# Start-up of the attention and FFN kernel: packed setup loads, placement of the semaphore offsets, and the first batch's gate-weight transpose

A Trainium2 kernel in raw Bass, reviewed for correctness before it was run.

## The reference

~~~python
import numpy as np
import jax
import jax.numpy as jnp
def _softmax(x, axis=-1):
    return jax.nn.softmax(x, axis=axis)
def _gelu(x):
    return jax.nn.gelu(x, approximate=True)
def _silu(x):
    return jax.nn.silu(x)
def _sigmoid(x):
    return jax.nn.sigmoid(x)
def _layernorm(x, axis=-1, eps=1e-05):
    m = jnp.mean(x, axis=axis, keepdims=True)
    v = jnp.var(x, axis=axis, keepdims=True)
    return (x - m) / jnp.sqrt(v + eps)
def _scatter_add(tgt, idx, src, axis=0):
    return tgt.at[idx].add(src)
def _segment_sum(src, seg, n):
    return jax.ops.segment_sum(src, seg, n)
kernel_name = 'mk_seq_preln_d1_jaxref_r8_322291'
def setup_inputs(seed: int=0):
    np.random.seed(seed)
    _w = jnp.asarray
    def _L0_attn_setup():
        import jax, jax.numpy as jnp
        import numpy as np
        D_MODEL = 128
        NUM_HEADS = 16
        D_K = D_MODEL // NUM_HEADS
        MAX_LEN = 128
        BATCH = 8
        SEQ = 128
        key = jax.random.key(seed)
        ks = jax.random.split(key, 12)
        s = 0.02
        inp = {'x': jax.random.normal(ks[0], (BATCH, SEQ, D_MODEL), dtype=jnp.float32), 'Wq': jax.random.normal(ks[1], (D_MODEL, D_MODEL), dtype=jnp.float32) * s, 'bq': jnp.zeros((D_MODEL,), dtype=jnp.float32), 'Wk': jax.random.normal(ks[2], (D_MODEL, D_MODEL), dtype=jnp.float32) * s, 'bk': jnp.zeros((D_MODEL,), dtype=jnp.float32), 'Wv': jax.random.normal(ks[3], (D_MODEL, D_MODEL), dtype=jnp.float32) * s, 'bv': jnp.zeros((D_MODEL,), dtype=jnp.float32), 'Wo': jax.random.normal(ks[4], (D_MODEL, D_MODEL), dtype=jnp.float32) * s, 'bo': jnp.zeros((D_MODEL,), dtype=jnp.float32), 'relative_k': jax.random.normal(ks[5], (2 * MAX_LEN - 1, D_K), dtype=jnp.float32), 'relative_v': jax.random.normal(ks[6], (2 * MAX_LEN - 1, D_K), dtype=jnp.float32)}
        return inp
    _L0_attn_in = _L0_attn_setup()
    def _L0_ffn_setup():
        import jax, jax.numpy as jnp
        import numpy as np
        TOP_K = 2
        def gelu(x):
            return jax.nn.gelu(x, approximate=False)
        key = jax.random.key(seed)
        ks = jax.random.split(key, 6)
        B, L, D, H, E, S = (4, 256, 128, 256, 8, 2)
        sd = 0.02
        return {'x': jax.random.normal(ks[0], (B, L, D), dtype=jnp.float32), 'router_w': jax.random.normal(ks[1], (D, E), dtype=jnp.float32) * sd, 'router_b': jnp.zeros((E,), dtype=jnp.float32), 'w1': jax.random.normal(ks[2], (E, D, H), dtype=jnp.float32) * sd, 'b1': jnp.zeros((E, H), dtype=jnp.float32), 'w2': jax.random.normal(ks[3], (E, H, D), dtype=jnp.float32) * sd, 'b2': jnp.zeros((E, D), dtype=jnp.float32), 'sw1': jax.random.normal(ks[4], (S, D, H), dtype=jnp.float32) * sd, 'sb1': jnp.zeros((S, H), dtype=jnp.float32), 'sw2': jax.random.normal(ks[5], (S, H, D), dtype=jnp.float32) * sd, 'sb2': jnp.zeros((S, D), dtype=jnp.float32)}
    _L0_ffn_in = _L0_ffn_setup()
    _d = {'L0_attn_x': _L0_attn_in['x'], 'L0_attn_Wq': _L0_attn_in['Wq'], 'L0_attn_bq': _L0_attn_in['bq'], 'L0_attn_Wk': _L0_attn_in['Wk'], 'L0_attn_bk': _L0_attn_in['bk'], 'L0_attn_Wv': _L0_attn_in['Wv'], 'L0_attn_bv': _L0_attn_in['bv'], 'L0_attn_Wo': _L0_attn_in['Wo'], 'L0_attn_bo': _L0_attn_in['bo'], 'L0_attn_relative_k': _L0_attn_in['relative_k'], 'L0_attn_relative_v': _L0_attn_in['relative_v'], 'L0_ffn_router_w': _L0_ffn_in['router_w'], 'L0_ffn_router_b': _L0_ffn_in['router_b'], 'L0_ffn_w1': _L0_ffn_in['w1'], 'L0_ffn_b1': _L0_ffn_in['b1'], 'L0_ffn_w2': _L0_ffn_in['w2'], 'L0_ffn_b2': _L0_ffn_in['b2'], 'L0_ffn_sw1': _L0_ffn_in['sw1'], 'L0_ffn_sb1': _L0_ffn_in['sb1'], 'L0_ffn_sw2': _L0_ffn_in['sw2'], 'L0_ffn_sb2': _L0_ffn_in['sb2']}
    _x0 = _d['L0_attn_x']
    _d['L0_attn_x'] = jax.random.normal(jax.random.fold_in(jax.random.key(seed), 1), (16, 512, 128), dtype=_x0.dtype)
    del _x0
    return _d
def reference(L0_attn_x, L0_attn_Wq, L0_attn_bq, L0_attn_Wk, L0_attn_bk, L0_attn_Wv, L0_attn_bv, L0_attn_Wo, L0_attn_bo, L0_attn_relative_k, L0_attn_relative_v, L0_ffn_router_w, L0_ffn_router_b, L0_ffn_w1, L0_ffn_b1, L0_ffn_w2, L0_ffn_b2, L0_ffn_sw1, L0_ffn_sb1, L0_ffn_sw2, L0_ffn_sb2):
    def _L0_attn_ref(x, Wq, bq, Wk, bk, Wv, bv, Wo, bo, relative_k, relative_v):
        import jax, jax.numpy as jnp
        import numpy as np
        D_MODEL = 128
        NUM_HEADS = 16
        D_K = D_MODEL // NUM_HEADS
        MAX_LEN = 128
        BATCH = 8
        SEQ = 128
        B, L, D = x.shape
        H, dk = (NUM_HEADS, D_K)
        Q = (x @ Wq.T + bq).reshape(B, L, H, dk).transpose(0, 2, 1, 3)
        K = (x @ Wk.T + bk).reshape(B, L, H, dk).transpose(0, 2, 1, 3)
        V = (x @ Wv.T + bv).reshape(B, L, H, dk).transpose(0, 2, 1, 3)
        rel_pos = jnp.arange(L)[None, :] - jnp.arange(L)[:, None] + (MAX_LEN - 1)
        rel_k = relative_k[rel_pos]
        rel_v = relative_v[rel_pos]
        scale = 1.0 / np.sqrt(dk).astype(np.float32)
        scores = jnp.einsum('bhld,bhrd->bhlr', Q, K) * scale
        scores = scores + jnp.einsum('bhld,lrd->bhlr', Q, rel_k)
        attn = jax.nn.softmax(scores, axis=-1)
        out = jnp.einsum('bhlr,bhrd->bhld', attn, V)
        out = out + jnp.einsum('bhlr,lrd->bhld', attn, rel_v)
        out = out.transpose(0, 2, 1, 3).reshape(B, L, D)
        return out @ Wo.T + bo
    def _L0_ffn_ref(x, router_w, router_b, w1, b1, w2, b2, sw1, sb1, sw2, sb2):
        import jax, jax.numpy as jnp
        import numpy as np
        TOP_K = 2
        def gelu(x):
            return jax.nn.gelu(x, approximate=False)
        B, L, D = x.shape
        E = router_b.shape[0]
        S = sw1.shape[0]
        xf = x.reshape(-1, D)
        sh = gelu(jnp.einsum('nd,sdh->snh', xf, sw1) + sb1[:, None, :])
        shared_out = (jnp.einsum('snh,shd->nd', sh, sw2) + sb2.sum(0)) / S
        gates = xf @ router_w + router_b
        topv, topi = jax.lax.top_k(gates, TOP_K)
        probs = jax.nn.softmax(topv, axis=-1)
        comb = jnp.einsum('nke,nk->ne', jax.nn.one_hot(topi, E, dtype=xf.dtype), probs)
        h = gelu(jnp.einsum('nd,edh->enh', xf, w1) + b1[:, None, :])
        y = jnp.einsum('enh,ehd->end', h, w2) + b2[:, None, :]
        moe_out = jnp.einsum('ne,end->nd', comb, y)
        return (shared_out + moe_out).reshape(B, L, D)
    x = L0_attn_x
    x = x + _L0_attn_ref(_layernorm(x, axis=-1), L0_attn_Wq, L0_attn_bq, L0_attn_Wk, L0_attn_bk, L0_attn_Wv, L0_attn_bv, L0_attn_Wo, L0_attn_bo, L0_attn_relative_k, L0_attn_relative_v)
    x = x + _L0_ffn_ref(_layernorm(x, axis=-1), L0_ffn_router_w, L0_ffn_router_b, L0_ffn_w1, L0_ffn_b1, L0_ffn_w2, L0_ffn_b2, L0_ffn_sw1, L0_ffn_sb1, L0_ffn_sw2, L0_ffn_sb2)
    return x
_drawn_inputs = setup_inputs
def setup_inputs(seed=0):
    import zlib
    import numpy as np
    out = dict(_drawn_inputs(seed))
    spreads = {'L0_attn_bq': (0.0, 0.703),
     'L0_attn_bk': (0.0, 0.8),
     'L0_attn_bv': (0.0, 0.358),
     'L0_attn_bo': (0.0, 0.1),
     'L0_ffn_router_b': (0.0, 0.1),
     'L0_ffn_b1': (0.0, 0.688),
     'L0_ffn_b2': (0.0, 0.1),
     'L0_ffn_sb1': (0.0, 0.689),
     'L0_ffn_sb2': (0.0, 0.1)}
    factors = {'L0_attn_Wk': 8.0, 'L0_attn_Wv': 8.0}
    for name, (base, spread) in spreads.items():
        noise = np.random.default_rng([zlib.crc32(name.encode()), seed]).standard_normal(out[name].shape)
        drawn = base * np.exp(spread * noise) if base else spread * noise
        out[name] = jnp.asarray(drawn.astype(out[name].dtype))
    for name, factor in factors.items():
        out[name] = (out[name] * factor).astype(out[name].dtype)
    return out
~~~

## The kernel before

This version passed the check below.

Parts that the change does not touch are left out, as marked.

~~~python
import math
from contextlib import ExitStack
import numpy as np
import concourse.bass as bass
from concourse import mybir
F32 = mybir.dt.float32
F16 = mybir.dt.float16
U32 = mybir.dt.uint32
U8 = mybir.dt.uint8
ALU = mybir.AluOpType
ACT = mybir.ActivationFunctionType
AX_X = mybir.AxisListType.X
P = 128
B, L, D = 16, 512, 128
H, DK = 16, 8
MAX_LEN = 128
NE, NS, HID = 8, 2, 256
EXPERTS = NS + NE
LN_EPS = 1e-5
SCALE = float(np.float32(1.0) / np.sqrt(DK).astype(np.float32))
PAIRS = B // 2
TOK = 2 * L
QT = 4
QUADS = 8
ROWS = QT * QUADS
STEPS = L // ROWS
RT = L // P
TILES = STEPS * QUADS
REL_K = 3 * QT * DK
WIN = L + ROWS - QT
RK_COLS = 2 * L - QT
RV_COLS = (L - ROWS) + L
NT = B * L // P
TPB = L // P
S_BANKS = 4
GROUPS = L // P
GROUP_STEPS = P // ROWS
FAR = 2
FAR_COLS = (RT - FAR) * P
KEYS = L + FAR_COLS
NEAR_GROUP = RT - FAR
START = 1
W_SCALE = 64.0
LOOK = 2
SLOTS = 4
LAG = 2
ACT_EVAC = (0, 1, 2, 4, 5, 6)
DVE_EVAC = (3, 7)
M4, M16, IOTA, M8 = 0, 4, 20, 28
IDENT = 36
CONSTS = IDENT + P
def attention_ffn(nc, x, wq_t, wk_t, wv_t, wo_t, bq, bk, bv, bo, rk_win, rv_win, rk_last, rv_last, rw, rb, w1, w2, b2,
                  sw1, sw2, sb2, b1_cols, consts, rel_scratch, out):
    with ExitStack() as ctx:
        def sb(name, shape, dt=F32):
            return ctx.enter_context(nc.sbuf_tensor(name, shape, dt))
        def sem(name):
            return ctx.enter_context(nc.semaphore(name))
        ps = ctx.enter_context(nc.psum_tensor("ps", [P, 8, 512], F32))
        x_pair = sb("x_pair", [P, 8, D])
        x_batch = x_pair[:, 0:TPB, :]
        attn_t = sb("attn_t", [P, B * L])
        const = sb("const", [P, CONSTS])
        m4, iota8, ident = const[:, M4:M4 + 4], const[:, IOTA:IOTA + NE], const[:, IDENT:IDENT + P]
        mask16h = sb("mask16h", [P, H], F16)
        mask8h = sb("mask8h", [P, DK], F16)
        mask4h = sb("mask4h", [P, QT, DK], F16)
        identh = sb("identh", [P, P], F16)
        wq_s, wk_s, wv_s, wo_s = (sb(n, [P, D]) for n in ("wq_s", "wk_s", "wv_s", "wo_s"))
        bq_col, bk_col, bks_col = (sb(n, [P, 1]) for n in ("bq_col", "bk_col", "bks_col"))
        rk_last_col, bk_far_col = (sb(n, [P, 1]) for n in ("rk_last_col", "bk_far_col"))
        rv_last_row = sb("rv_last_row", [P, D])
        bq_row, bv_row, bo_row = (sb(n, [P, D]) for n in ("bq_row", "bv_row", "bo_row"))
        rk_split = sb("rk_split", [REL_K, RK_COLS], F16)
        rw_s = sb("rw_s", [P, NE])
        rb_row = sb("rb_row", [P, NE])
        w1_s = sb("w1_s", [P, EXPERTS, HID])
        w2_s = sb("w2_s", [P, EXPERTS, 2, D])
        w1_h, w1_l = (sb(n, [P, EXPERTS, HID], F16) for n in ("w1_h", "w1_l"))
        w2_h, w2_l = (sb(n, [P, EXPERTS, 2, D], F16) for n in ("w2_h", "w2_l"))
        b1_s = sb("b1_s", [P, EXPERTS, 2])
        b2_s = sb("b2_s", [EXPERTS, D])
        half_pow = sb("half_pow", [P, 8])
        e_const = sb("e_const", [P, TPB])
        settled = sb("settled", [P, 1])
        stats = sb("stats", [P, 8, 6])
        mv = sb("mv", [P, 8, 2])
        var_eps = sb("var_eps", [P, 8])
        rstd = sb("rstd", [P, 8])
        xn = sb("xn", [P, 8, D])
        xn_t = sb("xn_t", [P, TOK])
        q_hi, q_lo = (sb(n, [P, TOK], F16) for n in ("q_hi", "q_lo"))
        k_hi, k_lo = (sb(n, [P, 2, KEYS], F16) for n in ("k_hi", "k_lo"))
        q_twice = sb("q_twice", [P, 2, TOK], F16)
        k_both = sb("k_both", [P, 2, 2, KEYS], F16)
        v_s = sb("v_s", [P, 8, D])
        v_far = sb("v_far", [P, 2, RT - FAR, D])
        q_nat = sb("q_nat", [P, 2, QT, D])
        q_split = sb("q_split", [P, 2, H, 3, QT, DK], F16)
        q_rel = sb("q_rel", [REL_K, P, 4, DK], F16)
# ... lines 101 to 113 left out
        probs = sb("probs", [P, QUADS, L])
        rk3 = probs[0:REL_K, 0:2, :].rearrange("p a c -> p (a c)")[:, 0:RK_COLS]
        probs_t = sb("probs_t", [P, QUADS, RT, P])
        v_masked = sb("v_masked", [P, 2 * ROWS, 4])
# ... lines 118 to 135 left out
        h_hi, h_lo = split[:, 0], split[:, 1]
        halves = probs_t[:].rearrange("p q r c -> p (q r c)").bitcast(F16).rearrange("p (a s k c) -> p a s k c", a=2, s=SLOTS, k=2)
        hid_h, hid_l = halves[:, 0], halves[:, 1]
        hid = probs[:, 0:4, :].rearrange("p (e k) c -> p e k c", e=2)
        loaded, ffn_loaded = sem("loaded"), sem("ffn_loaded")
        w_high, w_low = sem("w_high"), sem("w_low")
        setup_dve = sem("setup_dve")
        setup_pool = sem("setup_pool")
        x_landed, q_twice_landed, k_both_landed = sem("x_landed"), sem("q_twice_landed"), sem("k_both_landed")
        x_batch_landed = sem("x_batch_landed")
        var_ready, rstd_ready, xn_ready, xn_tr = sem("var_ready"), sem("rstd_ready"), sem("xn_ready"), sem("xn_tr")
        xn_t_ready, proj_done, hi_ready = sem("xn_t_ready"), sem("proj_done"), sem("hi_ready")
        dve_link, ln_link = sem("dve_link"), sem("ln_link")
        operands_ready, q_split_ready, q_rel_tr = sem("operands_ready"), sem("q_split_ready"), sem("q_rel_tr")
        q_rel_ready = sem("q_rel_ready")
        stat_ready, stat_rel_ready = sem("stat_ready"), sem("stat_rel_ready")
        rk_landed, rv_landed = (sem("rk_landed_even"), sem("rk_landed_odd")), sem("rv_landed")
        score_done, max_done, exp_done, inv_done = sem("score_done"), sem("max_done"), sem("exp_done"), sem("inv_done")
        norm_done, tr_done, evac_act, evac_dve = sem("norm_done"), sem("tr_done"), sem("evac_act"), sem("evac_dve")
        av_v_done, av_r_done, v_red, r_red = sem("av_v_done"), sem("av_r_done"), sem("v_red"), sem("r_red")
        step_link = sem("step_link")
        rel_tr, rel_t_ready, rel_stored = sem("rel_tr"), sem("rel_t_ready"), sem("rel_stored")
        rel_landed, rel_nat_tr, o_ready, wo_done = sem("rel_landed"), sem("rel_nat_tr"), sem("o_ready"), sem("wo_done")
        ffn_link, x1_var, x1_rstd = sem("ffn_link"), sem("x1_var"), sem("x1_rstd")
        hn_ready, hn_tr, h_ready = sem("hn_ready"), sem("hn_tr"), sem("h_ready")
        h_low, hid_high, hid_low = sem("h_low"), sem("hid_high"), sem("hid_low")
        gate_done, gap_ready, e_gap_ready, comb_ready = sem("gate_done"), sem("gap_ready"), sem("e_gap_ready"), sem("comb_ready")
        comb_tr, comb_t_ready, bias_done, bias_added = sem("comb_tr"), sem("comb_t_ready"), sem("bias_done"), sem("bias_added")
        up_done, gelu_done, down_done, y_used = sem("up_done"), sem("gelu_done"), sem("down_done"), sem("y_used")
        final_ready, stored = sem("final_ready"), sem("stored")
        LOADS = 13
        FFN_LOADS = 13
        SETUP_DVE = 10
        SETUP_POOL = 3
        counted = (bias_added, h_low, hid_high, ln_link, x_landed, q_twice_landed, k_both_landed, x_batch_landed, av_r_done, av_v_done, bias_done, comb_ready, comb_t_ready, comb_tr, dve_link,
                   e_gap_ready, evac_act, evac_dve, exp_done, ffn_link, final_ready, gap_ready, gate_done,
                   gelu_done, h_ready, hi_ready, hn_ready, hn_tr, inv_done, max_done, norm_done,
                   o_ready, operands_ready, proj_done, q_rel_ready, q_rel_tr, q_split_ready, r_red, rel_landed,
                   rel_nat_tr, rel_stored, rel_t_ready, rel_tr, *rk_landed, rstd_ready, rv_landed, score_done,
                   stat_ready, stat_rel_ready, step_link, stored, tr_done, up_done, v_red, var_ready,
                   wo_done, x1_rstd, x1_var, xn_ready, xn_t_ready, xn_tr, y_used)
        counted_back = (down_done, hid_low)
        block = ctx.enter_context(nc.Block())
        def bank_h(bank, n):
            return ps[:, bank, :].bitcast(F16)[:, 0:n]
        @block.sync
        def _(sp):
            for semaphore in counted:
                sp.sem_inc(semaphore, START)
            for semaphore in counted_back:
                sp.sem_inc(semaphore, SLOTS)
            def load(dst, src):
                sp.dma_start(dst, src).then_inc(loaded, 16)
            def load_ffn(dst, src):
                sp.dma_start(dst, src).then_inc(ffn_loaded, 16)
            x_rows = x.rearrange("(n t p) d -> n p t d", t=8, p=P)
            sp.dma_start(x_pair[:], x_rows[0, :, :, :]).then_inc(x_landed, 16)
            load(const[:], consts)
            for piece in range(3):
                load(rk3[piece * 32:piece * 32 + 32, :], rk_win)
            for dst, src in ((wq_s, wq_t), (wk_s, wk_t), (wv_s, wv_t)):
                load(dst[:], src)
            for dst, src in ((bq_col, bq), (bk_col, bk), (rk_last_col, rk_last)):
                load(dst[:], src.rearrange("(p a) -> p a", a=1))
            for dst, src in ((bq_row, bq), (bv_row, bv), (rv_last_row, rv_last)):
                load(dst[:], src.partition_broadcast(P))
            load_ffn(wo_s[:], wo_t)
            load_ffn(rw_s[:], rw)
            for dst, src in ((bo_row, bo), (rb_row, rb)):
                load_ffn(dst[:], src.partition_broadcast(P))
            load_ffn(w1_s[:, 0:NS, :], sw1.rearrange("e d h -> d e h"))
            load_ffn(w1_s[:, NS:, :], w1.rearrange("e d h -> d e h"))
            for k in range(2):
                load_ffn(w2_s[:, 0:NS, k, :], sw2[:, k * P:(k + 1) * P, :].rearrange("e h d -> h e d"))
                load_ffn(w2_s[:, NS:, k, :], w2[:, k * P:(k + 1) * P, :].rearrange("e h d -> h e d"))
            load_ffn(b1_s[:], b1_cols)
            load_ffn(b2_s[0:NS, :], sb2)
            load_ffn(b2_s[NS:, :], b2)
            def value_window(s, multiplied):
                at = sp.snap(sp.to_reg(ROWS * DK * 4 * s))
                blocks = rv_win.bitcast(U8)[:, bass.ds(at, RT * P * DK * 4)].rearrange("p (t c) -> p t c", t=RT)
                sp.wait_ge(av_r_done, START + multiplied)
                sp.dma_start(rv_step[:].bitcast(U8), blocks[:, :, 0:ROWS * DK * 4]).then_inc(rv_landed, 16)
            def double(pair):
                sp.wait_ge(hi_ready, START + pair * 4 + 2)
                for half in range(2):
                    for copy in range(2):
                        sp.dma_start(q_twice[64 * copy:64 * copy + 64, half, :], q_hi[64 * half:64 * half + 64, :]).then_inc(q_twice_landed, 16)
                sp.wait_ge(hi_ready, START + pair * 4 + 4)
                sp.wait_ge(operands_ready, START + pair * 6 + 4)
                for half in range(2):
                    for piece, keys in enumerate((k_hi, k_lo)):
                        sp.dma_start(k_both[64 * piece:64 * piece + 64, half, :, :], keys[64 * half:64 * half + 64, :, :]).then_inc(k_both_landed, 16)
            def pair_windows(pair, ahead):
                with sp.Fori(0, STEPS) as s:
# ... lines 231 to 273 left out
        def _(pool):
# ... lines 275 to 324 left out
            def low_rows(b, slot, e):
                pool.wait_ge(hid_high, START + b * EXPERTS + e + 1)
                n = slot * EXPERTS + e
                nc.gpsimd.tensor_tensor(hid_l[:, n % SLOTS, :, :], hid[:, n % 2, :, :], hid_h[:, n % SLOTS, :, :],
                                        ALU.subtract).then_inc(hid_low, 1)
            def batch(b, slot, ahead):
# ... lines 331 to 344 left out
        def _(act):
# ... lines 346 to 349 left out
            def high_queries(pair):
                for b in range(2):
                    act.wait_ge(proj_done, START + pair * 8 + b + 1)
                    nc.scalar.activation(q_hi[:, b * L:(b + 1) * L], ps[:, 2 + b, :], ACT.Identity,
                                         bias=bq_col[:, 0:1]).then_inc(hi_ready, 1)
            def high_keys(pair):
                for b in range(2):
                    act.wait_ge(proj_done, START + pair * 8 + 2 + b + 1)
                    nc.scalar.activation(k_hi[:, b, 0:L], ps[:, b, :], ACT.Identity, bias=bks_col[:, 0:1])
                    nc.scalar.activation(k_hi[:, b, L:KEYS], ps[:, b, FAR * P:L], ACT.Identity, bias=bk_far_col[:, 0:1]).then_inc(hi_ready, 1)
            def relative_queries(pair, b):
                for half in range(2):
# ... lines 362 to 395 left out
            def last_step(pair, ahead):
# ... lines 397 to 408 left out
                if ahead:
                    for b in range(2):
                        relative_queries(pair + 1, b)
                else:
                    prepare_h(0, 0)
                rel_out(pair, STEPS - 1)
            def high_weights(high, weights):
                nc.scalar.activation(high[:], weights[:], ACT.Copy, scale=W_SCALE).then_inc(w_high, 1)
            def pair_steps(pair, ahead):
# ... lines 418 to 424 left out
                if ahead:
                    key_window(pair + 1, 0, 0)
                else:
                    act.wait_ge(ffn_loaded, 16 * FFN_LOADS)
                    high_weights(w1_h, w1_s)
# ... lines 430 to 437 left out
            def hidden(b, slot, e):
                n = slot * EXPERTS + e
                act.wait_ge(hid_low, SLOTS + b * EXPERTS + e - 1)
                for k in range(2):
                    act.wait_ge(up_done, START + b * 20 + e * 2 + k + 1)
                    nc.scalar.activation(hid[:, n % 2, k, :], ps[:, 4 + k, :], ACT.Gelu, bias=b1_s[:, e, k:k + 1],
                                         scale=1.0 / W_SCALE).then_inc(gelu_done, 1)
                act.wait_ge(down_done, SLOTS + b * EXPERTS + e - SLOTS + 1)
                act.wait_ge(gelu_done, START + b * 20 + e * 2 + 2)
                nc.scalar.activation(hid_h[:, n % SLOTS, :, :], hid[:, n % 2, :, :], ACT.Copy).then_inc(hid_high, 1)
            def batch(b, slot, ahead):
                for e in range(EXPERTS):
# ... lines 450 to 457 left out
            rows_t(0)
            act.wait_ge(loaded, 16 * LOADS)
            act.wait_ge(setup_dve, SETUP_DVE)
            key_window(0, 0, 0, first=True)
# ... lines 462 to 474 left out
        def _(dve):
            class Links:
                def __init__(self, semaphore, before):
                    self.semaphore, self.before, self.n = semaphore, before, 0
                def __call__(self, ins):
                    self.n += 1
                    ins.then_inc(self.semaphore, 1)
                def wait(self):
                    dve.wait_ge(self.semaphore, START + self.before + self.n)
                def settle(self):
                    self.wait()
                    nc.vector.memset(settled[:], 0.0)
            LN_LINKS, SPLIT_LINKS = 9, 4
# ... lines 488 to 504 left out
            def low_queries(pair):
                for b in range(2):
                    dve.wait_ge(hi_ready, START + pair * 4 + b + 1)
                    cols = slice(b * L, (b + 1) * L)
                    nc.vector.scalar_tensor_tensor(q_lo[:, cols], ps[:, 2 + b, :], bq_col[:, 0:1], q_hi[:, cols], ALU.add,
                                                   ALU.subtract).then_inc(operands_ready, 1)
# ... lines 511 to 530 left out
            def values(pair):
                for b in range(2):
# ... lines 533 to 535 left out
                    nc.vector.tensor_tensor(v_far[:, b, :, :], ps[:, 4 + b, FAR * P:L].rearrange("p (t c) -> p t c", t=RT - FAR),
                                            rv_last_row[:].unsqueeze(1).broadcast_to([P, RT - FAR, D]), ALU.add).then_inc(operands_ready, 1)
            def queries(pair, s, odd, first=False):
                if not first:
# ... lines 540 to 560 left out
            STEP_LINKS = 2
# ... lines 562 to 626 left out
            def pair_steps(pair, ahead):
# ... lines 628 to 640 left out
                if ahead:
                    normalised(pair + 1)
                else:
                    dve.wait_ge(ffn_loaded, 16 * FFN_LOADS)
                    low_weights(0, w1_s, w1_h, w1_l)
                reduce_products(pair, STEPS - 2)
                last_step(pair, ahead)
            FFN_LINKS = 12
# ... lines 649 to 651 left out
            def prepare_residual(b, slot, link):
                dve.wait_ge(wo_done, START + b + 1)
                rows = acc[:, slot, :, :]
                dve.wait_ge(x_batch_landed, START + (b + 1) * 16)
                link(nc.vector.tensor_tensor(xn[:, 0:TPB, :], ps[:, 1, :].rearrange("p (t d) -> p t d", t=TPB), x_batch, ALU.add))
                link.wait()
                link(nc.vector.tensor_tensor(rows, xn[:, 0:TPB, :], bo_row[:].unsqueeze(1).broadcast_to([P, TPB, D]), ALU.add))
                link.wait()
                for t in range(TPB):
# ... lines 661 to 677 left out
            def prepare_gates(b, link):
# ... lines 679 to 691 left out
                nc.vector.tensor_tensor(gap[:], top8[:, :, 1], top8[:, :, 0], ALU.subtract).then_inc(gap_ready, 1)
            def prepare_comb(b, slot, link):
                dve.wait_ge(e_gap_ready, START + b + 1)
                link(nc.vector.tensor_scalar(prob2[:, :, 1], e_gap[:], 1.0, W_SCALE, ALU.add, ALU.mult))
# ... lines 696 to 712 left out
            def expert(b, slot, e):
                dve.wait_ge(down_done, SLOTS + b * EXPERTS + e + 1)
                for t in range(TPB):
                    last = nc.vector.scalar_tensor_tensor(acc[:, slot, t, :], ps[:, 6 + e % 2, t * D:(t + 1) * D],
                                                          comb[:, slot, t, e:e + 1], acc[:, slot, t, :], ALU.mult, ALU.add)
                last.then_inc(final_ready if e == EXPERTS - 1 else y_used, 1)
                if e < EXPERTS - 1:
                    dve.wait_ge(y_used, START + b * (EXPERTS - 1) + e + 1)
                else:
                    dve.wait_ge(final_ready, START + b + 1)
            def batch(b, slot, ahead):
                link = Links(ffn_link, (b + 1) * FFN_LINKS)
                for e in range(EXPERTS):
                    expert(b, slot, e)
                    if ahead:
# ... lines 728 to 738 left out
                        if e == 7:
                            prepare_comb(b + 1, 1 - slot, link)
                    if e == 2:
                        second_biases(b, slot)
                assert not ahead or link.n == FFN_LINKS, link.n
            def setup():
                dve.wait_ge(loaded, 16 * LOADS)
                nc.vector.tensor_copy(mask16h[:], const[:, M16:M16 + H]).then_inc(setup_dve, 1)
                nc.vector.tensor_copy(mask8h[:], const[:, M8:M8 + DK]).then_inc(setup_dve, 1)
                nc.vector.tensor_copy(mask4h[:], m4.unsqueeze(2).broadcast_to([P, QT, DK])).then_inc(setup_dve, 1)
                nc.vector.tensor_copy(identh[:], ident).then_inc(setup_dve, 1)
                nc.vector.tensor_copy(rk_split[:], rk3).then_inc(setup_dve, 1)
                nc.vector.tensor_scalar(wk_s[:], wk_s[:], SCALE, None, ALU.mult).then_inc(setup_dve, 1)
                nc.vector.tensor_scalar(bks_col[:], bk_col[:], SCALE, None, ALU.mult).then_inc(setup_dve, 1)
                nc.vector.tensor_tensor(rv_last_row[:], rv_last_row[:], bv_row[:], ALU.add).then_inc(setup_dve, 1)
                dve.wait_ge(setup_dve, 8)
                nc.vector.tensor_tensor(bk_far_col[:], bks_col[:], rk_last_col[:], ALU.add).then_inc(setup_dve, 1)
                nc.vector.tensor_tensor(rk_split[32:64, :], rk3[32:64, :], rk_split[32:64, :], ALU.subtract).then_inc(setup_dve, 1)
                dve.wait_ge(setup_dve, SETUP_DVE)
                dve.wait_ge(setup_pool, SETUP_POOL)
# ... lines 759 to 775 left out
        def _(pe):
            pe.wait_ge(loaded, 16 * LOADS)
            def rows_t(pair):
                for half in range(2):
# ... lines 780 to 786 left out
            def project_queries(pair):
                pe.wait_ge(xn_t_ready, START + pair * 2 + 2)
                project(wq_s, 2)
            def project_keys(pair):
                project(wk_s, 0)
            def natural_queries(pair):
                pe.wait_ge(operands_ready, START + pair * 6 + 2)
                for b in range(2):
                    for l in range(QT):
                        rows = xn_t[:, b * L:(b + 1) * L].rearrange("p (q l) -> p l q", l=QT)[:, l, :]
                        last = nc.tensor.matmul(ps[:, 2 + b, l * D:(l + 1) * D], rows, wq_s[:], start=True, stop=True)
                    last.then_inc(proj_done, 1)
            def relative_queries(pair, b):
# ... lines 800 to 807 left out
            def project_values(pair):
                for b in range(2):
                    for t in range(RT):
                        last = nc.tensor.matmul(ps[:, 4 + b, t * D:(t + 1) * D], xn_t[:, b * L + t * P:b * L + (t + 1) * P], wv_s[:],
                                                start=True, stop=True)
                    last.then_inc(proj_done, 1)
# ... lines 814 to 816 left out
            def scores(pair, s, q, odd, group, first):
# ... lines 818 to 823 left out
                def keys(b):
                    return b.rearrange("k (a c) -> k a c", c=FAR * P)[:, 0::2, :] if group == 0 else b[:, 0:L]
                def columns(b):
                    return b.rearrange("p (a c) -> p a c", c=FAR * P) if group == 0 else b
                for b in range(2):
                    for half in range(2):
# ... lines 830 to 832 left out
                for b in range(2):
                    nc.tensor.matmul(columns(ps[b * 64:b * 64 + 64, q % S_BANKS, :]), stat_lo[odd][:, b, q, :, :].rearrange("p a c -> p (a c)"),
                                     keys(k_hi[:, b, :]), start=False, stop=False, skip_group_check=True)
                near = FAR * P if group == 0 else L
                window = (ROWS - QT) - QT * q
                nc.tensor.matmul(ps[:, q % S_BANKS, 0:near], stat_rel[odd][:, q, :, :, :].rearrange("k g l h -> k (g l h)"),
                                 rk_step[:, odd, window:window + near], start=False, stop=True, skip_group_check=True).then_inc(score_done, 1)
            def transposes(pair, s, q):
                pe.wait_ge(norm_done, START + pair * TILES + s * QUADS + q + 1)
                if q >= 2:
                    if q - 2 in ACT_EVAC:
                        pe.wait_ge(evac_act, START + (pair * STEPS + s) * len(ACT_EVAC) + ACT_EVAC.index(q - 2) + 1)
                    else:
                        pe.wait_ge(evac_dve, START + (pair * STEPS + s) * len(DVE_EVAC) + DVE_EVAC.index(q - 2) + 1)
                for rt in range(RT):
                    last = nc.tensor.transpose(ps[:, 4 + q % 2, rt * P:(rt + 1) * P], probs[:, q, rt * P:(rt + 1) * P], ident)
                last.then_inc(tr_done, 1)
            def value_products(pair, s, group):
# ... lines 851 to 854 left out
                for b in range(2):
                    for rt in range(RT):
                        for g in range(4):
                            at = b * 64 + (g // 2) * 32
                            cols = probs_t[:, :, rt, at:at + 32].rearrange("p q (l h) -> p q l h", l=QT)[:, :, :, (g % 2) * 4:(g % 2) * 4 + 4]
                            values = v_s[:, b * 4 + rt, :] if rt < group + FAR else v_far[:, b, rt - FAR, :]
                            last = nc.tensor.matmul(ps[32 * g:32 * g + 32, 6, b * P:(b + 1) * P], values[:, 32 * g:32 * g + 32], cols,
                                                    start=rt == 0, stop=rt == RT - 1, skip_group_check=True)
                last.then_inc(av_v_done, 1)
# ... lines 864 to 892 left out
            def last_step(pair, ahead):
                s = STEPS - 1
                for q in range(QUADS):
# ... lines 896 to 900 left out
                    if ahead:
                        if q == 1:
                            rows_t(pair + 1)
                        if q == 3:
                            project_queries(pair + 1)
                        if q == 5:
                            project_keys(pair + 1)
                    else:
                        if q == 1:
                            prepare_attention(0)
                        if q == 4:
                            pe.wait_ge(ffn_loaded, 16 * FFN_LOADS)
                            prepare_output(0)
                        if q == 7:
                            prepare_h(0)
                if ahead:
                    natural_queries(pair + 1)
                value_products(pair, s, GROUPS - 1)
                if ahead:
                    relative_queries(pair + 1, 0)
                else:
                    prepare_gates(0, 0)
                relative_products(pair, s, GROUPS - 1)
                if ahead:
                    relative_queries(pair + 1, 1)
                    project_values(pair + 1)
                rel_transposes(pair, s)
                if ahead:
                    operands(pair + 1)
                else:
                    prepare_comb(0, 0)
            def pair_steps(pair, ahead):
                step(pair, 0, 0, 0, 0, first=True, rel=False)
                pe.wait_ge(operands_ready, START + pair * 6 + 6)
                for s in range(1, NEAR_GROUP * GROUP_STEPS + 1):
                    step(pair, s, s % 2, s // GROUP_STEPS, (s - 1) // GROUP_STEPS, rel=s > 1)
                with pe.Fori(NEAR_GROUP * GROUP_STEPS // 2, STEPS // 2 - 1) as i:
                    step(pair, 2 * i + 1, 1, GROUPS - 1, GROUPS - 1)
                    step(pair, 2 * i + 2, 0, GROUPS - 1, GROUPS - 1)
                step(pair, STEPS - 1, 1, GROUPS - 1, GROUPS - 1)
                last_step(pair, ahead)
            def prepare_attention(b):
                pe.wait_ge(rel_landed, START + (b + 1) * 16 * TPB)
                for t in range(TPB):
                    last = nc.tensor.transpose(ps[:, 0, t * P:(t + 1) * P], rel_nat[:, t, :, :].rearrange("p h d -> p (h d)"), ident)
                last.then_inc(rel_nat_tr, 1)
            def prepare_output(b):
                pe.wait_ge(o_ready, START + b + 1)
                for t in range(TPB):
                    last = nc.tensor.matmul(ps[:, 1, t * D:(t + 1) * D], o_sum_t[:, t * P:(t + 1) * P], wo_s[:], start=True, stop=True)
                last.then_inc(wo_done, 1)
            def prepare_h(b):
                pe.wait_ge(hn_ready, START + b + 1)
                for t in range(TPB):
                    last = nc.tensor.transpose(ps[:, 0, t * P:(t + 1) * P], xn[:, t, :], ident)
                last.then_inc(hn_tr, 1)
            def prepare_gates(b, slot):
                pe.wait_ge(h_ready, START + 2 * b + 1)
                for t in range(TPB):
                    last = nc.tensor.matmul(ps[:, 2, t * NE:(t + 1) * NE], h_t[:, slot, t * P:(t + 1) * P], rw_s[:], start=True, stop=True)
                last.then_inc(gate_done, 1)
            def prepare_comb(b, slot):
                pe.wait_ge(comb_ready, START + b + 1)
                for t in range(TPB):
# ... lines 965 to 971 left out
            def up(b, slot, e):
                if e == 0:
                    pe.wait_ge(h_low, START + b + 1)
                for k in range(2):
                    pe.wait_ge(gelu_done, START + b * 20 + (e * 2 + k - 1 if e else 0))
                    cols = slice(k * P, (k + 1) * P)
                    nc.tensor.matmul(ps[:, 4 + k, :], w1_h[:, e, cols], h_hi[:, slot, :], start=True, stop=False)
                    nc.tensor.matmul(ps[:, 4 + k, :], w1_h[:, e, cols], h_lo[:, slot, :], start=False, stop=False)
                    nc.tensor.matmul(ps[:, 4 + k, :], w1_l[:, e, cols], h_hi[:, slot, :], start=False, stop=True).then_inc(up_done, 1)
            def down(b, slot, e):
                pe.wait_ge(hid_low, SLOTS + b * EXPERTS + e + 1)
                if e >= 2:
                    pe.wait_ge(y_used, START + b * (EXPERTS - 1) + e - 1)
                else:
                    pe.wait_ge(final_ready, START + b)
                place = (slot * EXPERTS + e) % SLOTS
                for t in range(TPB):
                    for k in range(2):
                        rows = slice(t * P, (t + 1) * P)
                        y = ps[:, 6 + e % 2, t * D:(t + 1) * D]
                        nc.tensor.matmul(y, hid_h[:, place, k, rows], w2_h[:, e, k, :], start=k == 0, stop=False)
                        nc.tensor.matmul(y, hid_h[:, place, k, rows], w2_l[:, e, k, :], start=False, stop=False)
                        last = nc.tensor.matmul(y, hid_l[:, place, k, rows], w2_h[:, e, k, :], start=False, stop=k == 1)
                last.then_inc(down_done, 1)
            def batch(b, slot, ahead):
                for e in range(EXPERTS):
# ... lines 998 to 1002 left out
                    if ahead:
                        if e == 0:
                            prepare_attention(b + 1)
                        if e == 1:
                            prepare_output(b + 1)
                        if e == 4:
                            prepare_h(b + 1)
                        if e == 5:
                            prepare_gates(b + 1, 1 - slot)
                        if e == 9:
                            prepare_comb(b + 1, 1 - slot)
                    if e == 1:
                        second_biases(b)
            rows_t(0)
            pe.wait_ge(setup_dve, SETUP_DVE)
            project_queries(0)
            project_keys(0)
            natural_queries(0)
            project_values(0)
            for b in range(2):
                relative_queries(0, b)
            operands(0)
            with pe.Fori(0, PAIRS - 1) as pair:
                pair_steps(pair, True)
            pair_steps(PAIRS - 1, False)
            pe.wait_ge(rel_t_ready, START + PAIRS * STEPS)
            pe.wait_ge(w_low, 3)
            for e in range(LOOK):
                up(0, 0, e)
            with pe.Fori(0, B // 2 - 1) as i:
                batch(2 * i, 0, True)
                batch(2 * i + 1, 1, True)
            batch(B - 2, 0, True)
            batch(B - 1, 1, False)
def relative_windows(table_k, table_v):
    n = 2 * MAX_LEN - 1
    def at(apart):
        index = apart + MAX_LEN - 1
        return np.clip(np.where(index < 0, index + n, index), 0, n - 1)
    rows, cols = np.arange(QT)[:, None], np.arange(RK_COLS)[None, :]
    keys = table_k[at(cols - (L - QT) - rows)]
    rk = np.ascontiguousarray(keys.transpose(0, 2, 1).reshape(QT * DK, RK_COLS))
    part, cols = np.arange(P)[:, None], np.arange(RV_COLS)[None, :]
    rv = np.ascontiguousarray(table_v[at(part - cols + (L - P))].reshape(P, RV_COLS * DK))
    return rk, rv
def constants():
    row = np.arange(P)[:, None]
    c = np.zeros((P, CONSTS), np.float32)
    c[:, M4:M4 + 4] = (row // DK) % 4 == np.arange(4)[None, :]
    c[:, M16:M16 + H] = row // DK == np.arange(H)[None, :]
    c[:, IOTA:IOTA + NE] = np.arange(NE)[None, :]
    c[:, M8:M8 + DK] = (row // DK) % 8 == np.arange(DK)[None, :]
    c[:, IDENT:] = np.eye(P)
    return c
def kernel(**inputs):
    import concourse.bacc as bacc
    from concourse.bass_utils import run_bass_kernel_spmd
    given = {name: np.asarray(a) for name, a in inputs.items()}
    rk, rv = relative_windows(given["L0_attn_relative_k"], given["L0_attn_relative_v"])
    arrays = {"x": given["L0_attn_x"].reshape(B * L, D)}
    for name in ("Wq", "Wk", "Wv", "Wo"):
        arrays[name.lower() + "_t"] = given["L0_attn_" + name].T
    for name in ("bq", "bk", "bv", "bo"):
        arrays[name] = given["L0_attn_" + name]
    arrays |= {"rk_win": rk, "rv_win": rv}
    for name in ("k", "v"):
        arrays["r" + name + "_last"] = np.tile(given["L0_attn_relative_" + name][2 * MAX_LEN - 2], H)
    for name, short in (("router_w", "rw"), ("router_b", "rb"), ("w1", "w1"), ("w2", "w2"), ("b2", "b2"),
                        ("sw1", "sw1"), ("sw2", "sw2"), ("sb2", "sb2")):
        arrays[short] = given["L0_ffn_" + name]
    b1 = np.concatenate([given["L0_ffn_sb1"], given["L0_ffn_b1"]])
    arrays["b1_cols"] = b1.reshape(EXPERTS, 2, P).transpose(2, 0, 1)
    arrays["consts"] = constants()
    nc = bacc.Bacc("TRN2", target_bir_lowering=False, num_devices=1)
    args, in_map = [], {}
    for name, a in arrays.items():
        a = np.ascontiguousarray(a)
        in_map["in_" + name] = a
        args.append(nc.dram_tensor("in_" + name, a.shape, mybir.dt.from_np(a.dtype), kind="ExternalInput").ap())
    args.append(nc.dram_tensor("rel_scratch", (B * H, L * DK), F32, kind="Internal").ap())
    args.append(nc.dram_tensor("out", (B * L, D), F32, kind="ExternalOutput").ap())
    attention_ffn(nc, *args)
    r = run_bass_kernel_spmd(nc, [in_map], core_ids=[0])
    return r.results[0]["out"].reshape(B, L, D)
~~~

## The change

The change shortens the kernel's prologue. Thirteen small setup DMAs become five by packing the Q/K/V weights, the column vectors, the row vectors and the tripled relative-key window on the host. The Sync engine now issues these loads before it runs through the long list of semaphore offsets, so the transfers overlap with that work. At the start of the FFN, the first two up-projections are issued ahead of the first transpose of the combine weights, which is the order the steady-state batches already use.

~~~diff
--- before.py
+++ after.py
@@ -48,9 +48,9 @@
 DVE_EVAC = (3, 7)
 M4, M16, IOTA, M8 = 0, 4, 20, 28
 IDENT = 36
 CONSTS = IDENT + P
-def attention_ffn(nc, x, wq_t, wk_t, wv_t, wo_t, bq, bk, bv, bo, rk_win, rv_win, rk_last, rv_last, rw, rb, w1, w2, b2,
+def attention_ffn(nc, x, w_qkv, cols, rows, wo_t, bo, rk_win, rv_win, rw, rb, w1, w2, b2,
                   sw1, sw2, sb2, b1_cols, consts, rel_scratch, out):
     with ExitStack() as ctx:
         def sb(name, shape, dt=F32):
             return ctx.enter_context(nc.sbuf_tensor(name, shape, dt))
@@ -65,13 +65,16 @@
         mask16h = sb("mask16h", [P, H], F16)
         mask8h = sb("mask8h", [P, DK], F16)
         mask4h = sb("mask4h", [P, QT, DK], F16)
         identh = sb("identh", [P, P], F16)
-        wq_s, wk_s, wv_s, wo_s = (sb(n, [P, D]) for n in ("wq_s", "wk_s", "wv_s", "wo_s"))
-        bq_col, bk_col, bks_col = (sb(n, [P, 1]) for n in ("bq_col", "bk_col", "bks_col"))
-        rk_last_col, bk_far_col = (sb(n, [P, 1]) for n in ("rk_last_col", "bk_far_col"))
-        rv_last_row = sb("rv_last_row", [P, D])
-        bq_row, bv_row, bo_row = (sb(n, [P, D]) for n in ("bq_row", "bv_row", "bo_row"))
+        w_qkv_s = sb("w_qkv_s", [P, 3, D])
+        wq_s, wk_s, wv_s = (w_qkv_s[:, i, :] for i in range(3))
+        wo_s = sb("wo_s", [P, D])
+        cols_s, rows_s = sb("cols_s", [P, 3]), sb("rows_s", [P, 3, D])
+        bq_col, bk_col, rk_last_col = (cols_s[:, i:i + 1] for i in range(3))
+        bq_row, bv_row, rv_last_row = (rows_s[:, i, :] for i in range(3))
+        bks_col, bk_far_col = sb("bks_col", [P, 1]), sb("bk_far_col", [P, 1])
+        bo_row = sb("bo_row", [P, D])
         rk_split = sb("rk_split", [REL_K, RK_COLS], F16)
         rw_s = sb("rw_s", [P, NE])
         rb_row = sb("rb_row", [P, NE])
         w1_s = sb("w1_s", [P, EXPERTS, HID])
@@ -162,9 +165,9 @@
         gate_done, gap_ready, e_gap_ready, comb_ready = sem("gate_done"), sem("gap_ready"), sem("e_gap_ready"), sem("comb_ready")
         comb_tr, comb_t_ready, bias_done, bias_added = sem("comb_tr"), sem("comb_t_ready"), sem("bias_done"), sem("bias_added")
         up_done, gelu_done, down_done, y_used = sem("up_done"), sem("gelu_done"), sem("down_done"), sem("y_used")
         final_ready, stored = sem("final_ready"), sem("stored")
-        LOADS = 13
+        LOADS = 5
         FFN_LOADS = 13
         SETUP_DVE = 10
         SETUP_POOL = 3
         counted = (bias_added, h_low, hid_high, ln_link, x_landed, q_twice_landed, k_both_landed, x_batch_landed, av_r_done, av_v_done, bias_done, comb_ready, comb_t_ready, comb_tr, dve_link,
@@ -179,27 +182,23 @@
         def bank_h(bank, n):
             return ps[:, bank, :].bitcast(F16)[:, 0:n]
         @block.sync
         def _(sp):
-            for semaphore in counted:
-                sp.sem_inc(semaphore, START)
-            for semaphore in counted_back:
-                sp.sem_inc(semaphore, SLOTS)
             def load(dst, src):
                 sp.dma_start(dst, src).then_inc(loaded, 16)
             def load_ffn(dst, src):
                 sp.dma_start(dst, src).then_inc(ffn_loaded, 16)
             x_rows = x.rearrange("(n t p) d -> n p t d", t=8, p=P)
             sp.dma_start(x_pair[:], x_rows[0, :, :, :]).then_inc(x_landed, 16)
             load(const[:], consts)
-            for piece in range(3):
-                load(rk3[piece * 32:piece * 32 + 32, :], rk_win)
-            for dst, src in ((wq_s, wq_t), (wk_s, wk_t), (wv_s, wv_t)):
-                load(dst[:], src)
-            for dst, src in ((bq_col, bq), (bk_col, bk), (rk_last_col, rk_last)):
-                load(dst[:], src.rearrange("(p a) -> p a", a=1))
-            for dst, src in ((bq_row, bq), (bv_row, bv), (rv_last_row, rv_last)):
-                load(dst[:], src.partition_broadcast(P))
+            load(w_qkv_s[:], w_qkv)
+            load(cols_s[:], cols)
+            load(rows_s[:].rearrange("p a d -> p (a d)"), rows.partition_broadcast(P))
+            load(rk3, rk_win)
+            for semaphore in counted:
+                sp.sem_inc(semaphore, START)
+            for semaphore in counted_back:
+                sp.sem_inc(semaphore, SLOTS)
             load_ffn(wo_s[:], wo_t)
             load_ffn(rw_s[:], rw)
             for dst, src in ((bo_row, bo), (rb_row, rb)):
                 load_ffn(dst[:], src.partition_broadcast(P))
@@ -926,10 +925,8 @@
                     project_values(pair + 1)
                 rel_transposes(pair, s)
                 if ahead:
                     operands(pair + 1)
-                else:
-                    prepare_comb(0, 0)
             def pair_steps(pair, ahead):
                 step(pair, 0, 0, 0, 0, first=True, rel=False)
                 pe.wait_ge(operands_ready, START + pair * 6 + 6)
                 for s in range(1, NEAR_GROUP * GROUP_STEPS + 1):
@@ -1028,8 +1025,9 @@
             pe.wait_ge(rel_t_ready, START + PAIRS * STEPS)
             pe.wait_ge(w_low, 3)
             for e in range(LOOK):
                 up(0, 0, e)
+            prepare_comb(0, 0)
             with pe.Fori(0, B // 2 - 1) as i:
                 batch(2 * i, 0, True)
                 batch(2 * i + 1, 1, True)
             batch(B - 2, 0, True)
@@ -1059,15 +1057,13 @@
     from concourse.bass_utils import run_bass_kernel_spmd
     given = {name: np.asarray(a) for name, a in inputs.items()}
     rk, rv = relative_windows(given["L0_attn_relative_k"], given["L0_attn_relative_v"])
     arrays = {"x": given["L0_attn_x"].reshape(B * L, D)}
-    for name in ("Wq", "Wk", "Wv", "Wo"):
-        arrays[name.lower() + "_t"] = given["L0_attn_" + name].T
-    for name in ("bq", "bk", "bv", "bo"):
-        arrays[name] = given["L0_attn_" + name]
-    arrays |= {"rk_win": rk, "rv_win": rv}
-    for name in ("k", "v"):
-        arrays["r" + name + "_last"] = np.tile(given["L0_attn_relative_" + name][2 * MAX_LEN - 2], H)
+    arrays["w_qkv"] = np.stack([given["L0_attn_" + name].T for name in ("Wq", "Wk", "Wv")], 1)
+    last_k, last_v = (np.tile(given["L0_attn_relative_" + name][2 * MAX_LEN - 2], H) for name in ("k", "v"))
+    arrays["cols"] = np.stack([given["L0_attn_bq"], given["L0_attn_bk"], last_k], 1)
+    arrays["rows"] = np.concatenate([given["L0_attn_bq"], given["L0_attn_bv"], last_v])
+    arrays |= {"wo_t": given["L0_attn_Wo"].T, "bo": given["L0_attn_bo"], "rk_win": np.concatenate([rk] * 3), "rv_win": rv}
     for name, short in (("router_w", "rw"), ("router_b", "rb"), ("w1", "w1"), ("w2", "w2"), ("b2", "b2"),
                         ("sw1", "sw1"), ("sw2", "sw2"), ("sb2", "sb2")):
         arrays[short] = given["L0_ffn_" + name]
     b1 = np.concatenate([given["L0_ffn_sb1"], given["L0_ffn_b1"]])
~~~

## The check

The check is the build for the chip, then a run in the instruction-level simulator with its race detector on. The run must end, and the outputs must be finite and agree with the reference within bounds. The ways it can end:

A. it passes
B. a data race: two accesses to the same memory (SBUF, PSUM or DRAM) that nothing orders, a PSUM bank conflict among them
C. a semaphore race: a wait that different increments can meet, or an increment or clear that is not ordered with a wait and can change what the wait sees
D. deadlock or hang: instructions wait on each other for ever, whether the build finds the cycle, the simulator stops, or the run times out
E. NaN or inf turns up in an output or on the way
F. wrong values: finite, but they differ from the reference by more than the check allows
G. a read of memory that was never written or still holds another tile's data, or an access out of bounds
H. the build refuses the kernel: no space, an operand or instruction that the hardware rules do not allow, or a check of the builder such as low-precision accumulation
I. the chip stops the program with an error

## The review, before the run

**Packing.** `w_qkv` is stacked on axis 1 to [128, 3, 128], and `w_qkv_s[:, i, :]` gives q, k, v in that order. `cols` holds bq, bk, last_k and `rows` holds bq, bv, last_v; both match the unpacking. `np.concatenate([rk] * 3)` is [96, 1020], and `rk3` is 96 × 1020. The insertion order of `arrays` matches the new signature. The in-place updates of `wk_s` and `rv_last_row` touch only their own slices. Safe.

**`loaded`.** The loads are const, w_qkv, cols, rows and rk3, which is five against `LOADS = 5`. The visible waits ask for the full 80. Safe.

**`prepare_comb(0, 0)` moved.** `up(0, 0, 1)` waits for `gelu_done`, so ACT must reach `hidden(0, 0, 0)` without waiting for `comb_tr`. Steady state already has this shape: PE transposes for b+1 at e == 9, after the next batch's first two ups. An evacuation placed before the first hidden, or a DVE wait on `comb_tr` ahead of `w_low`, would deadlock. That code is not shown, but the steady-state order argues against it.

Banks 4 and 5 are free by then, because `value_products` reads all of `probs_t` and so needs every evacuation. `down` still follows the `comb_ready` wait, so banks 6 and 7 keep their order. Probably safe.

**Semaphore offsets.** This is the place that deserves the least trust. Before, `sp.sem_inc(semaphore, START)` ran for all of `counted` before the first DMA was issued. Anything downstream of a landing was therefore ordered after every offset. Now the x load and all five setup loads precede the increments.

- `x_landed`: SP's +1 and the DMA's +16 are unordered, but a wait for 17 needs both. By the Trainium skill's DMA page an HWDGE copy may post part of its 16 early; 17 still needs all of it.
- `ln_link` is fourth in `counted` and `x_landed` fifth, so DVE's wait for 17 orders it. Safe.
- `var_ready` (56th) and `rstd_ready` (46th): with one producer increment per pair, a wait for 2 needs both increments. Safe if so.
- `xn_ready` is 60th. DVE's knowledge of SP reaches only as far as `var_ready`. The PE `rows_t` runs `for half in range(2)`, and its wait appears to be per half, START + pair * 2 + half + 1. The first wait is then for 2. DVE can post its two increments without hearing from SP again. The value 2 can come from {SP, DVE1} or from {DVE1, DVE2}: different increments can meet one wait.
- `xn_tr` is 62nd, after `xn_t_ready`. PE posts one increment per half and the evacuating engine appears to wait per half. {SP, PE1} and {PE1, PE2} both give 2.
- `xn_t_ready` is 61st. PE waits for START + 2 = 3, which needs SP and both halves. From there every offset up to the 61st is ordered, so `proj_done`, `hi_ready`, `operands_ready` and the main loop are safe.
- `y_used`, `down_done` and `hid_low` also come after `xn_t_ready`, but their producers run far later and SP issues further ordered work first.

A late offset only makes a wait pass later. The data is present whichever pair of increments meets it, so values would be right and nothing hangs. By time, SP would most likely finish its 65 increments before the layernorm posts `xn_ready`. A detector that works from ordering does not use that timing, and no wait orders SP's increment of `xn_ready` or `xn_tr` with the producer's. The kernel elsewhere avoids such mixing: `evac_act` and `evac_dve` are separate, and `rk_landed` is split into even and odd.

**Numerics and initialisation.** Arithmetic is unchanged, and every packed tile is fully written before the `loaded` waits pass. Safe.

Chances: A 34, B 4, C 50, D 6, E 1, F 1, G 1, H 3, I 0.

Forecast: C.

## The result

The version failed with a semaphore race.

~~~text
SemaphoreRace: PE (I-4330) waits for semaphore $112 xn_ready >= 5, which can be met by SP (I-117) (incremented it to 1), DVE (I-2291) (incremented it to 2), DVE (I-2292) (incremented it to 3), DVE (I-2293) (incremented it to 4), DVE (I-2294) (incremented it to 5) and also by DVE (I-2291) (incremented it to 2), DVE (I-2292) (incremented it to 3), DVE (I-2293) (incremented it to 4), DVE (I-2294) (incremented it to 5), DVE (I-2295) (incremented it to 6), DVE (I-2296) (incremented it to 7), DVE (I-2297) (incremented it to 8), DVE (I-2298) (incremented it to 9): on hardware the wait may pass after either.
~~~

## The repair

A later version passed the same check. Against the failing version:

~~~diff
--- before.py
+++ after.py
@@ -164,19 +164,19 @@
         h_low, hid_high, hid_low = sem("h_low"), sem("hid_high"), sem("hid_low")
         gate_done, gap_ready, e_gap_ready, comb_ready = sem("gate_done"), sem("gap_ready"), sem("e_gap_ready"), sem("comb_ready")
         comb_tr, comb_t_ready, bias_done, bias_added = sem("comb_tr"), sem("comb_t_ready"), sem("bias_done"), sem("bias_added")
         up_done, gelu_done, down_done, y_used = sem("up_done"), sem("gelu_done"), sem("down_done"), sem("y_used")
         final_ready, stored = sem("final_ready"), sem("stored")
         LOADS = 5
         FFN_LOADS = 13
         SETUP_DVE = 10
         SETUP_POOL = 3
-        counted = (bias_added, h_low, hid_high, ln_link, x_landed, q_twice_landed, k_both_landed, x_batch_landed, av_r_done, av_v_done, bias_done, comb_ready, comb_t_ready, comb_tr, dve_link,
+        counted = (bias_added, h_low, hid_high, ln_link, q_twice_landed, k_both_landed, x_batch_landed, av_r_done, av_v_done, bias_done, comb_ready, comb_t_ready, comb_tr, dve_link,
                    e_gap_ready, evac_act, evac_dve, exp_done, ffn_link, final_ready, gap_ready, gate_done,
                    gelu_done, h_ready, hi_ready, hn_ready, hn_tr, inv_done, max_done, norm_done,
                    o_ready, operands_ready, proj_done, q_rel_ready, q_rel_tr, q_split_ready, r_red, rel_landed,
                    rel_nat_tr, rel_stored, rel_t_ready, rel_tr, *rk_landed, rstd_ready, rv_landed, score_done,
                    stat_ready, stat_rel_ready, step_link, stored, tr_done, up_done, v_red, var_ready,
                    wo_done, x1_rstd, x1_var, xn_ready, xn_t_ready, xn_tr, y_used)
         counted_back = (down_done, hid_low)
         block = ctx.enter_context(nc.Block())
         def bank_h(bank, n):
@@ -192,18 +192,19 @@
             load(const[:], consts)
             load(w_qkv_s[:], w_qkv)
             load(cols_s[:], cols)
             load(rows_s[:].rearrange("p a d -> p (a d)"), rows.partition_broadcast(P))
             load(rk3, rk_win)
             for semaphore in counted:
                 sp.sem_inc(semaphore, START)
             for semaphore in counted_back:
                 sp.sem_inc(semaphore, SLOTS)
+            sp.sem_inc(x_landed, START)
             load_ffn(wo_s[:], wo_t)
             load_ffn(rw_s[:], rw)
             for dst, src in ((bo_row, bo), (rb_row, rb)):
                 load_ffn(dst[:], src.partition_broadcast(P))
             load_ffn(w1_s[:, 0:NS, :], sw1.rearrange("e d h -> d e h"))
             load_ffn(w1_s[:, NS:, :], w1.rearrange("e d h -> d e h"))
             for k in range(2):
                 load_ffn(w2_s[:, 0:NS, k, :], sw2[:, k * P:(k + 1) * P, :].rearrange("e h d -> h e d"))
                 load_ffn(w2_s[:, NS:, k, :], w2[:, k * P:(k + 1) * P, :].rearrange("e h d -> h e d"))
~~~

## Which parts matter

Each of these was run through the same check:

- only the part of the repair at lines 173 to 173 (from `counted = (bias_added, h_low, hid_high, ln_link, x_landed, q_twice_lan`) of the failing version: deadlocked ("DeadlockException: Deadlock detected! / simulate(): machine quiescent with 36 timeline(s) still parked — deadlock: /   core 0 I-136: parked on SemWait { wait: SyncWait { sync_type: semaphore, id: 116, ant_name: Some("hi_ready"), wait_mode: sem_ge_imm, wait_value: Some(3), wait_reg: None }, receive_overhead_ns: 0 }")
- only the part of the repair at lines 201 to 201 (from `load_ffn(wo_s[:], wo_t)`) of the failing version: failed with a semaphore race ("SemaphoreRace: SP (I-123) increments semaphore 106:x_landed from 17 to 18 and is not ordered after DVE (I-2271)'s wait for it >= 17, which can be met by SP (I-52) (incremented it to 16) and also by SP (I-52) (incremented it to 16) and this update: on hardware the wait may pass after either.")

## Why

The fault is the new place of the offset loop in the Sync block. Before the change, `sp.sem_inc(semaphore, START)` ran for every entry of `counted` ahead of the first DMA. Whatever waited for the x load was therefore ordered after every offset. In the failing version the x load and five setup loads are issued first, and `x_landed` is the fifth entry of `counted`, while `xn_ready` is the sixtieth.

The instruction numbers agree. The x load is SP I-52 in the second run of parts. Five loads follow as I-53 to I-57, so the first offset is I-58 and the sixtieth is I-117. That is the instruction the message names for `xn_ready`.

DVE's wait for `x_landed` >= 17 needs the DMA's 16 and SP's fifth offset. Once it passes, SP's later offsets are still open, and DVE posts I-2291 to I-2298 on `xn_ready` without being ordered after I-117.

PE waits for `xn_ready` >= 5, which fits START plus four increments. One set that reaches 5 is SP's 1 plus four from DVE. Another leaves SP out: five DVE increments already make 5, and the tool lists all eight. The values printed beside them, 2 to 9, come from the simulated order, in which SP came first.

The repair takes `x_landed` out of `counted` and adds `sp.sem_inc(x_landed, START)` after both offset loops. The wait for 17 then still needs DMA and offset, but the offset is now SP's last. In SP's program order every other offset precedes it, so everything DVE posts after that wait is ordered after SP's `xn_ready` offset. PE's wait then has one set that can meet it. This is a real ordering, not a silencing, and the setup loads still go out ahead of the offsets.

The two lines are one move, and the runs of parts show that neither works alone.

- With only the removal, `x_landed` can reach 16 but not 17 from the first load. In code order on SP, the loads and offsets come first and the wait of `double`, `sp.wait_ge(hi_ready, START + pair * 4 + 2)`, comes later; with pair 0 it asks for 3, where I-136 is parked. ACT supplies `hi_ready` only after PE's projections, which need `xn_t_ready` and so the normalised rows that lie behind DVE's wait for `x_landed`. SP thus waits for ACT, ACT for PE and PE for DVE, while DVE waits for an increment that is absent. The message as printed shows only I-136, which by its number and its wait is SP's; the rest of the chain is read from the code, parts of which are left out.
- With only the addition, `x_landed` gets the offset twice. I-123 raises it from 17 to 18 and is not ordered after DVE's wait for 17, so that wait becomes ambiguous.

The packing of the weights, columns, rows and relative keys, `LOADS = 5` and the move of `prepare_comb(0, 0)` stay in the version that passed, so none of them had to be undone to cure the failure.

The evidence does not settle whether other late offsets raced too, `xn_tr` for one. The message names only `xn_ready`, and the repair orders them all at once. Moving only `xn_ready` ahead of `x_landed` in `counted` was not run.

## On a chip

Only the checker appears to object. If the wait passes without SP's offset, five DVE increments have arrived where four were meant, and a late offset can only delay a wait. This rests on the code and the arithmetic of the message, which says the wait may pass after either set; no run on a chip is shown.

## The review in hindsight

The review was right in letter, semaphore and mechanism. The deciding step was to ask what the first landing still orders once the offsets follow the loads: "`xn_ready` is 60th. DVE's knowledge of SP reaches only as far as `var_ready`." From there it found two sets of increments for one PE wait, one with SP and one without, which is the shape of the message.

The counts were off. The review supposed one increment per half and a wait for 2; the run shows eight DVE increments and a wait for 5. The lines concerned are left out, and the review said "appears"; the conclusion did not hang on the number, since both waits ask for a part of what DVE posts.

It named `xn_tr` as equally exposed; no run confirms or denies that. Its remark that a late offset only delays a wait agrees with the arithmetic of the reported sets. Its clearing of the packing, of `LOADS` and of the moved `prepare_comb` is borne out by the repaired version, which keeps all three. A chance of 34 for passing looks high afterwards, since the review had already written out two sets that meet the same wait, though it had to infer that wait from lines left out.

## What to carry to other kernels

When initial semaphore increments are moved behind the first DMA, look at each offset and ask which wait orders it before the first producer's increment on the same semaphore. If nothing orders it so, and a consumer waits for a part of what the producer can post before it needs an answer from that consumer, the producer's surplus can stand in for the missing offset, and the checker can report a race. Giving the offset of `x_landed`, the semaphore that the producer waits for before it posts, after all other offsets in the same engine's program restored the order here. It must be moved, not dropped or doubled: dropping it deadlocked and doubling it raced.
